# A change to a kernel

A Trainium2 kernel in raw Bass. Each change is traced through the code before it is run; then its result is given, and at the end why.

## The inputs

From the reference program:

~~~python
kernel_name = 'mk_adaln_ffn_d1_seqx_r4_86e2f0'
_drawn_inputs = setup_inputs
def setup_inputs(seed: int=0):
    np.random.seed(seed)
    _w = jnp.asarray
    def _rec_inputs():
        import jax
        import jax.numpy as jnp
        _rk = jax.random.key(seed)
        x = -7.109e-05 + 0.9999 * jax.random.normal(jax.random.fold_in(_rk, 1), (8, 256, 1024), jnp.float32)
        _lenS = 256 - jax.random.randint(jax.random.fold_in(_rk, 7), (8,), 0, max(1, 256 // 4) + 1, jnp.int32)
        _lenS2 = 256 - jax.random.randint(jax.random.fold_in(_rk, 8), (8,), 0, max(1, 256 // 4) + 1, jnp.int32)
        itok_B_0_15 = jax.random.randint(jax.random.fold_in(_rk, 11), (8,), 0, 16, jnp.int32)
        return (x, itok_B_0_15)
    x, itok_B_0_15 = _rec_inputs()
    def _L0_cond_setup():
        import jax, jax.numpy as jnp
        import numpy as np
        MAX_LORAS = 16
        IN, OUT = (1024, 1024)
        B, S = (8, 512)
        key = jax.random.key(seed)
        k1, k2, k3 = jax.random.split(key, 3)
        x = jax.random.normal(k1, (B, S, IN), dtype=jnp.float32)
        adapter_ids = jax.random.randint(k2, (B,), 0, MAX_LORAS)
        weight = jax.random.normal(k3, (MAX_LORAS, OUT, IN), dtype=jnp.float32) * 0.02
        return {'x': x, 'adapter_ids': adapter_ids, 'weight': weight}
    _L0_cond_all = _L0_cond_setup()
    _L0_cond_in = {k: v for k, v in _L0_cond_all.items() if k in ('weight',)}
    del _L0_cond_all
    def _L0_ffn_setup():
        import jax, jax.numpy as jnp
        import numpy as np
        B, L, H, Dh, M = (4, 512, 16, 64, 256)
        D = H * Dh
        key = jax.random.key(seed)
        kx, ku, kd, kp = jax.random.split(key, 4)
        x = jax.random.normal(kx, (B, L, D), dtype=jnp.float32)
        up = jax.random.normal(ku, (H, Dh, M), dtype=jnp.float32)
        down = jax.random.normal(kd, (H, M, Dh), dtype=jnp.float32)
        perm = jax.random.permutation(kp, D)
        return {'x': x, 'up': up, 'down': down, 'perm': perm}
    _L0_ffn_all = _L0_ffn_setup()
    _L0_ffn_in = {k: v for k, v in _L0_ffn_all.items() if k in ('up', 'down', 'perm')}
    del _L0_ffn_all
    return {'x': x, 'itok_B_0_15': itok_B_0_15, 'L0_cond_weight': _L0_cond_in['weight'], 'L0_ffn_up': _L0_ffn_in['up'], 'L0_ffn_down': _L0_ffn_in['down'], 'L0_ffn_perm': _L0_ffn_in['perm']}
def setup_inputs(seed=0):
    import zlib
    import numpy as np
    out = dict(_drawn_inputs(seed))
    spreads = {}
    factors = {}
    for name, (base, spread) in spreads.items():
        noise = np.random.default_rng([zlib.crc32(name.encode()), seed]).standard_normal(out[name].shape)
        drawn = base * np.exp(spread * noise) if base else spread * noise
        out[name] = jnp.asarray(drawn.astype(out[name].dtype))
    for name, factor in factors.items():
        out[name] = (out[name] * factor).astype(out[name].dtype)
    return out
~~~

## The kernel

This version passes the check below.

~~~python
from contextlib import ExitStack
import numpy as np
import concourse.bass as bass
from concourse import mybir
F32 = mybir.dt.float32
F32R = mybir.dt.float32r
I32 = mybir.dt.int32
ALU = mybir.AluOpType
ACT = mybir.ActivationFunctionType
P = 128
B, S, D = 8, 256, 1024
NW = 16
H, DH, M = 16, 64, 256
KT = D // P
OU = 256
OT = OU // P
LPB = D // OU
BC = 2
CH = B // BC
TOK = BC * S
LU = BC * LPB
FU = H // 2
MT = M // P
HALF = KT // 2
NL = B * LPB
NF = CH * FU
FIRST = [(0, 1), (1, 3), (3, 5), (5, KT)]
PIECES = len(FIRST)
X_BY_ACT = 3
X_AHEAD = 2
WARM = 4
WRAW, WS, XS = 4, 2, 2
YS, TG, SS, HS, XR = 4, 6, 2, 4, 9
PAIR, LEAD = 2, 6
L_GROUPS = NL // PAIR
PAIRS = NF // PAIR
GROUPS = PAIRS + LEAD + 1
UP_GROUPS = (4, 5)
UP_HEADS = FU // len(UP_GROUPS)
UP_AFTER, DOWN_AFTER = 7, 9
LATE = NF // 2
LATE_BLOCKS = {7: (0, 1), 8: (2, 3), 9: (4, 5, 6, 7)}
SPLIT_BLOCKS = (FU - 2, FU - 1)
def build(nc, x_cols, x_rows, x_late, w, up, down, perm, ids, out_rows, out_late):
    y_rows = nc.dram_tensor("y_rows", [CH * D, TOK], F32, kind="Internal").ap()
    ctx = ExitStack()
    with ctx:
        def sb(name, shape, dt):
            return ctx.enter_context(nc.sbuf_tensor(name, shape, dt))
        def pb(name, shape):
            return ctx.enter_context(nc.psum_tensor(name, shape, F32))
        def sem(name):
            return ctx.enter_context(nc.semaphore(name))
        table = sb("table", [P, 1], F32)
        idx = sb("idx", [P, CH, FU], I32)
        idx_late = sb("idx_late", [P, 2, FU], I32)
        w_raw = sb("w_raw", [P, WRAW, KT, OU], F32)
        w_hi = sb("w_hi", [P, WS, KT, OU], F32R)
        w_lo = sb("w_lo", [P, WS, KT, OU], F32R)
        x_raw = sb("x_raw", [P, KT, S], F32)
        x_pair = sb("x_pair", [P, XS, KT, 2, S], F32R)
        x_hi, x_lo = x_pair[:, :, :, 0, :], x_pair[:, :, :, 1, :]
        up_hi = sb("up_hi", [P, FU, M], F32R)
        up_lo = sb("up_lo", [P, FU, M], F32R)
        down_sb = sb("down_sb", [P, H, MT, DH], F32)
        y_out = sb("y_out", [P, YS, OT, S], F32)
        t_raw = sb("t_raw", [P, TG, TOK], F32)
        t_hi = sb("t_hi", [P, SS, TOK], F32R)
        t_lo = sb("t_lo", [P, SS, TOK], F32R)
        hidden = sb("hidden", [P, HS, MT, 2, TOK], F32)
        rows = sb("rows", [P, XR, TOK], F32)
        ones = rows[:, 0, :]
        late_rows = w_raw.rearrange("p w k o -> p (w k o)").rearrange("p (f t) -> p f t", t=2 * TOK)
        up_raw = hidden[:, 0, :, :, :].rearrange("p m h t -> p (m h t)").rearrange("p (f m) -> p f m", f=FU)
        ps = [pb(f"ps{i}", [P, 2, TOK]) for i in range(4)]
        perm_in = sem("perm_in")
        first_w_in = [[sem(f"first_w_in{g}_{n}") for n in range(PIECES)] for g in range(PAIR)]
        first_x_in = [sem(f"first_x_in{n}") for n in range(PIECES)]
        w_in = [sem(f"w_in{i}") for i in range(WRAW)]
        x_in = sem("x_in")
        up_in = sem("up_in")
        down_in = sem("down_in")
        y_parked = [sem(f"y_parked{i}") for i in range(YS)]
        t_in = [sem(f"t_in{i}") for i in range(TG)]
        rows_in = [sem(f"rows_in{i}") for i in range(XR)]
        late_rows_in = [sem(f"late_rows_in{i}") for i in range(FU)]
        out_written = [sem(f"out_written{i}") for i in range(XR)]
        late_out_written = sem("late_out_written")
        ones_set = sem("ones_set")
        first_w_hi = [sem(f"first_w_hi{g}") for g in range(PAIR)]
        first_w_lo = [sem(f"first_w_lo{g}") for g in range(PAIR)]
        first_x_hi = sem("first_x_hi")
        first_x_lo = sem("first_x_lo")
        idx_ready = sem("idx_ready")
        w_hi_done = sem("w_hi_done")
        w_lo_done = sem("w_lo_done")
        x_hi_done = sem("x_hi_done")
        x_lo_done = sem("x_lo_done")
        up_hi_done = sem("up_hi_done")
        up_lo_done = sem("up_lo_done")
        lora_done = sem("lora_done")
        y_summed = sem("y_summed")
        t_hi_done = sem("t_hi_done")
        t_lo_done = sem("t_lo_done")
        up_done = sem("up_done")
        gelu_done = sem("gelu_done")
        down_done = sem("down_done")
        added = sem("added")
        block = ctx.enter_context(nc.Block(no_gpsimd_drain=True))
        def late_half(f):
            return slice(f // FU % 2 * TOK, (f // FU % 2 + 1) * TOK)
        def row_place(f):
            return late_rows[:, f % FU, late_half(f)] if f >= LATE else rows[:, f % XR, :]
        def lora_of(j):
            return range(PAIR * j, PAIR * (j + 1)) if j < L_GROUPS else range(0)
        def up_of(j):
            return range(PAIR * (j - LEAD), PAIR * (j - LEAD + 1)) if 0 <= j - LEAD < PAIRS else range(0)
        def down_of(j):
            return range(PAIR * (j - LEAD - 1), PAIR * (j - LEAD)) if 0 <= j - LEAD - 1 < PAIRS else range(0)
        def up_banks(f, m):
            j = f // PAIR + LEAD
            return ps[2 * ((j + f) % 2) + m]
        def down_bank(f):
            j = f // PAIR + LEAD + 1
            return ps[2 * (j % 2)][:, f % 2, :]
        def y_bank(g, o):
            j = g // PAIR
            pair = g % PAIR if j == LEAD + 1 else 1 - g % PAIR
            return ps[2 * ((j + 1) % 2) + pair][:, o, :].rearrange("p (c s) -> p c s", c=2)
        def split_ahead(j):
            return L_GROUPS - 1 <= j and j + 1 - LEAD < PAIRS
        def w_landed(g):
            return 16 * (g // WRAW + (g % WRAW > 1))
        @block.sync
        def _(sp):
            def adapter_of(b):
                return sp.value_load(ids[0:1, b:b + 1], min_val=0, max_val=NW - 1)
            def w_rows(adapter, i, k):
                return w[bass.ds(adapter * LPB + i, 1), :, k, :].rearrange("a p k o -> (a p) k o")
            def load_w(g, adapter):
                if WRAW <= g < WRAW + PAIR:
                    sp.wait_ge(first_w_lo[g - WRAW], PIECES)
                elif g >= WRAW + PAIR:
                    sp.wait_ge(w_lo_done, 2 * (g - WRAW - PAIR + 1))
                sp.dma_start(w_raw[:, g % WRAW, :, :], w_rows(adapter, g % LPB, slice(0, KT))).then_inc(w_in[g % WRAW], 16)
            def load_x(b):
                if b == 1:
                    sp.wait_ge(first_x_lo, PIECES)
                else:
                    sp.wait_ge(x_lo_done, b - 1)
                sp.dma_start(x_raw[:, :, :], x_cols[b, :, :, :]).then_inc(x_in, 16)
            adapter = adapter_of(0)
            def load_first_w(g, n):
                k = slice(*FIRST[n])
                sp.dma_start(w_raw[:, g, k, :], w_rows(adapter, g, k)).then_inc(first_w_in[g][n], 16)
            for n in range(PIECES):
                load_first_w(0, n)
                if n + 1 >= X_BY_ACT and n + 1 < PIECES:
                    k = slice(*FIRST[n + 1])
                    sp.dma_start(x_raw[:, k, :], x_cols[0, :, k, :]).then_inc(first_x_in[n + 1], 16)
                if n > 0:
                    load_first_w(1, n - 1)
            load_first_w(1, PIECES - 1)
            for g in range(2, NL):
                if g % LPB == 0:
                    adapter = adapter_of(g // LPB)
                load_w(g, adapter)
                if g % LPB == 3 and g // LPB + 1 < B:
                    load_x(g // LPB + 1)
                if g == UP_AFTER:
                    sp.dma_start(up_raw[:, :, :], up).then_inc(up_in, 16)
                if g == DOWN_AFTER:
                    sp.dma_start(down_sb[:, :, :, :], down).then_inc(down_in, 16)
        @block.gpsimd
        def _(pool):
            pool.dma_start(idx[:, 0, :], perm).then_inc(perm_in, 16)
            pool.wait_ge(perm_in, 16)
            for chunk in range(1, CH):
                nc.gpsimd.tensor_scalar(idx[:, chunk, :], idx[:, 0, :], D * chunk, None, ALU.add).then_inc(idx_ready, 1)
            for half in range(2):
                nc.gpsimd.tensor_scalar(idx_late[:, half, :], idx[:, 0, :], 2, half, ALU.mult, ALU.add).then_inc(idx_ready, 1)
            pool.wait_ge(idx_ready, CH - 1 + 2)
            def rows_of(f):
                return bass.IndirectOffsetOnAxis(ap=idx[:, f // FU, f % FU:f % FU + 1], axis=0)
            def gather_t(f):
                chunk = f // FU
                if f % FU == 0:
                    for s in range(YS):
                        pool.wait_ge(y_parked[s], 16 * (LU // YS) * (chunk + 1))
                if f >= TG:
                    pool.wait_ge(t_lo_done, f - TG + 1)
                nc.gpsimd.indirect_dma_start(t_raw[:, f % TG, :], None, y_rows[0:D * (chunk + 1), :],
                                             rows_of(f)).then_inc(t_in[f % TG], 16)
            def gather_rows(f):
                if f >= XR:
                    pool.wait_ge(out_written[f % XR], 16 * (f // XR))
                nc.gpsimd.indirect_dma_start(row_place(f), None, x_rows, rows_of(f)).then_inc(rows_in[f % XR], 16)
            def block_rows(b):
                return bass.IndirectOffsetOnAxis(ap=idx[:, 0, b:b + 1], axis=0)
            def gather_late_rows(b):
                g = NL - WRAW + b // 2
                pool.wait_ge(w_lo_done, 2 * (g - PAIR + 1))
                nc.gpsimd.indirect_dma_start(late_rows[:, b, :], None, x_late, block_rows(b)).then_inc(late_rows_in[b], 16)
            def scatter(f):
                pool.wait_ge(added, f + 1)
                nc.gpsimd.indirect_dma_start(out_rows, rows_of(f), row_place(f), None).then_inc(out_written[f % XR], 16)
            def scatter_late(f):
                if f % FU in SPLIT_BLOCKS or f >= NF - FU:
                    pool.wait_ge(added, f + 1)
                if f % FU in SPLIT_BLOCKS:
                    half = bass.IndirectOffsetOnAxis(ap=idx_late[:, f // FU % 2, f % FU:f % FU + 1], axis=0)
                    nc.gpsimd.indirect_dma_start(out_late.rearrange("d (h t) -> (d h) t", h=2), half, row_place(f),
                                                 None).then_inc(late_out_written, 16)
                elif f >= NF - FU:
                    nc.gpsimd.indirect_dma_start(out_late, block_rows(f % FU), late_rows[:, f % FU, :],
                                                 None).then_inc(late_out_written, 16)
            for p in range(-2, PAIRS + 2):
                for f in (2 * p + 4, 2 * p + 5):
                    if f < NF:
                        gather_t(f)
                for f in (2 * p - 4, 2 * p - 3):
                    if 0 <= f < LATE:
                        scatter(f)
                    elif f >= LATE:
                        scatter_late(f)
                for f in (2 * p + 3, 2 * p + 4):
                    if 0 <= f < LATE:
                        gather_rows(f)
                for b in LATE_BLOCKS.get(p, ()):
                    gather_late_rows(b)
            for s in range(XR):
                pool.wait_ge(out_written[s], 16 * ((LATE - 1 - s) // XR + 1))
            pool.wait_ge(late_out_written, 16 * (FU + len(SPLIT_BLOCKS)))
        @block.scalar
        def _(act):
            def w_high(g):
                act.wait_ge(w_in[g % WRAW], w_landed(g))
                act.wait_ge(lora_done, OT * (g - WS + 1))
                for n in range(2):
                    k = slice(n * HALF, (n + 1) * HALF)
                    nc.scalar.activation(w_hi[:, g % WS, k, :], w_raw[:, g % WRAW, k, :], ACT.Copy).then_inc(w_hi_done, 1)
            def x_high(b):
                act.wait_ge(x_in, 16 * b)
                if b >= XS:
                    act.wait_ge(lora_done, OT * LPB * (b - XS + 1))
                nc.scalar.activation(x_hi[:, b % XS, :, :], x_raw[:, :, :], ACT.Copy).then_inc(x_hi_done, 1)
            def up_high(n):
                f = slice(n * UP_HEADS, (n + 1) * UP_HEADS)
                act.wait_ge(up_in, 16)
                nc.scalar.activation(up_hi[:, f, :], up_raw[:, f, :], ACT.Copy).then_inc(up_hi_done, 1)
            def y_park(g):
                row = (g // LU) * D + (g % LPB) * OU
                tok = (g // LPB % BC) * S
                act.wait_ge(y_summed, OT * (g + 1))
                act.dma_start(y_rows[row:row + OU, tok:tok + S].rearrange("(o p) s -> p o s", o=OT),
                              y_out[:, g % YS, :, :]).then_inc(y_parked[g % YS], 16)
            def t_high(f):
                act.wait_ge(t_in[f % TG], 16 * (f // TG + 1))
                if f >= SS:
                    act.wait_ge(up_done, MT * (f - SS + 1))
                nc.scalar.activation(t_hi[:, f % SS, :], t_raw[:, f % TG, :], ACT.Copy).then_inc(t_hi_done, 1)
            def gelu(f):
                if f == 0:
                    act.wait_ge(up_lo_done, len(UP_GROUPS))
                if f >= HS:
                    act.wait_ge(down_done, f - HS + 1)
                for m in range(MT):
                    act.wait_ge(up_done, MT * f + m + 1)
                    nc.scalar.activation(hidden[:, f % HS, m, :, :], up_banks(f, m)[:, :, :], ACT.Gelu).then_inc(gelu_done, 1)
            for n in range(X_BY_ACT):
                k = slice(*FIRST[n])
                act.dma_start(x_raw[:, k, :], x_cols[0, :, k, :]).then_inc(first_x_in[n], 16)
            def first_x_high(n):
                k = slice(*FIRST[n])
                act.wait_ge(first_x_in[n], 16)
                nc.scalar.activation(x_hi[:, 0, k, :], x_raw[:, k, :], ACT.Copy).then_inc(first_x_hi, 1)
            def first_w_high(g, n):
                k = slice(*FIRST[n])
                act.wait_ge(first_w_in[g][n], 16)
                nc.scalar.activation(w_hi[:, g, k, :], w_raw[:, g, k, :], ACT.Copy).then_inc(first_w_hi[g], 1)
            act.wait_ge(ones_set, 1)
            nc.scalar.activation(table[:, :], ones[:, 0:1], ACT.Gelu)
            for n in range(X_AHEAD):
                first_x_high(n)
            for n in range(PIECES):
                if n >= X_AHEAD:
                    first_x_high(n)
                first_w_high(0, n)
                if n > 0:
                    first_w_high(1, n - 1)
            first_w_high(1, PIECES - 1)
            for j in range(GROUPS):
                if j < L_GROUPS:
                    if PAIR * j % LPB == PAIR and PAIR * j // LPB + 1 < B:
                        x_high(PAIR * j // LPB + 1)
                    for f in up_of(j):
                        t_high(f)
                    if j + 1 < L_GROUPS:
                        w_high(PAIR * (j + 1))
                    y_park(PAIR * j)
                    if j in UP_GROUPS:
                        up_high(UP_GROUPS.index(j))
                    y_park(PAIR * j + 1)
                for f in up_of(j):
                    gelu(f)
                    if split_ahead(j):
                        t_high(f + PAIR)
                if j + 1 < L_GROUPS:
                    w_high(PAIR * (j + 1) + 1)
        @block.vector
        def _(dve):
            def w_low(g):
                for n in range(2):
                    k = slice(n * HALF, (n + 1) * HALF)
                    dve.wait_ge(w_hi_done, 2 * (g - PAIR) + n + 1)
                    nc.vector.tensor_tensor(w_lo[:, g % WS, k, :], w_raw[:, g % WRAW, k, :],
                                            w_hi[:, g % WS, k, :].bitcast(F32), ALU.subtract).then_inc(w_lo_done, 1)
            def x_low(b):
                dve.wait_ge(x_hi_done, b)
                nc.vector.tensor_tensor(x_lo[:, b % XS, :, :], x_raw[:, :, :], x_hi[:, b % XS, :, :].bitcast(F32),
                                        ALU.subtract).then_inc(x_lo_done, 1)
            def up_low(n):
                f = slice(n * UP_HEADS, (n + 1) * UP_HEADS)
                dve.wait_ge(up_hi_done, n + 1)
                nc.vector.tensor_tensor(up_lo[:, f, :], up_raw[:, f, :], up_hi[:, f, :].bitcast(F32),
                                        ALU.subtract).then_inc(up_lo_done, 1)
            def t_low(f):
                dve.wait_ge(t_hi_done, f + 1)
                nc.vector.tensor_tensor(t_lo[:, f % SS, :], t_raw[:, f % TG, :], t_hi[:, f % SS, :].bitcast(F32),
                                        ALU.subtract).then_inc(t_lo_done, 1)
            def y_sum(g):
                if g >= YS:
                    dve.wait_ge(y_parked[g % YS], 16 * (g // YS))
                for o in range(OT):
                    dve.wait_ge(lora_done, OT * g + o + 1)
                    nc.vector.tensor_reduce(y_out[:, g % YS, o, :], y_bank(g, o).rearrange("p c s -> p s c"),
                                            mybir.AxisListType.X, ALU.add).then_inc(y_summed, 1)
            def add_x(f):
                if f >= LATE:
                    dve.wait_ge(late_rows_in[f % FU], 16)
                else:
                    dve.wait_ge(rows_in[f % XR], 16 * (f // XR + 1))
                dve.wait_ge(down_done, f + 1)
                nc.vector.tensor_tensor(row_place(f), down_bank(f), row_place(f), ALU.add).then_inc(added, 1)
            def first_x_low(n):
                k = slice(*FIRST[n])
                dve.wait_ge(first_x_hi, n + 1)
                nc.vector.tensor_tensor(x_lo[:, 0, k, :], x_raw[:, k, :], x_hi[:, 0, k, :].bitcast(F32),
                                        ALU.subtract).then_inc(first_x_lo, 1)
            def first_w_low(g, n):
                k = slice(*FIRST[n])
                dve.wait_ge(first_w_hi[g], n + 1)
                nc.vector.tensor_tensor(w_lo[:, g, k, :], w_raw[:, g, k, :], w_hi[:, g, k, :].bitcast(F32),
                                        ALU.subtract).then_inc(first_w_lo[g], 1)
            nc.vector.memset(ones, 1.0).then_inc(ones_set, 1)
            for n in range(X_AHEAD):
                first_x_low(n)
            for n in range(PIECES):
                if n >= X_AHEAD:
                    first_x_low(n)
                first_w_low(0, n)
                if n > 0:
                    first_w_low(1, n - 1)
            first_w_low(1, PIECES - 1)
            for j in range(GROUPS):
                if j > 0:
                    for f in down_of(j - 1):
                        add_x(f)
                if j < L_GROUPS:
                    if j > 0:
                        w_low(PAIR * j + 1)
                    if PAIR * j % LPB == PAIR and PAIR * j // LPB + 1 < B:
                        x_low(PAIR * j // LPB + 1)
                    for f in up_of(j):
                        t_low(f)
                    y_sum(PAIR * j)
                    if up_of(j):
                        y_sum(PAIR * j + 1)
                    if j + 1 < L_GROUPS:
                        w_low(PAIR * (j + 1))
                    if j in UP_GROUPS:
                        up_low(UP_GROUPS.index(j))
                    if not up_of(j):
                        y_sum(PAIR * j + 1)
                if split_ahead(j):
                    for f in up_of(j):
                        t_low(f + PAIR)
            for f in down_of(GROUPS - 1):
                add_x(f)
        @block.tensor
        def _(pe):
            def warm():
                pe.wait_ge(ones_set, 1)
                for n in range(WARM):
                    nc.tensor.matmul(ps[0][:, 1, :], ones[:, 0:P], ones, start=True, stop=True)
            def first_lora_piece(g, n):
                ks = range(*FIRST[n])
                pe.wait_ge(first_x_lo, n + 1)
                pe.wait_ge(first_w_hi[g], n + 1)
                for o in range(OT):
                    col = slice(o * P, (o + 1) * P)
                    for k in ks:
                        nc.tensor.matmul(y_bank(g, o), w_hi[:, g, k, col], x_pair[:, 0, k, :, :], start=(k == 0), stop=False)
                pe.wait_ge(first_w_lo[g], n + 1)
                for o in range(OT):
                    col = slice(o * P, (o + 1) * P)
                    for k in ks:
                        last = nc.tensor.matmul(y_bank(g, o)[:, 0, :], w_lo[:, g, k, col], x_hi[:, 0, k, :], start=False, stop=(k == KT - 1))
                    if n == PIECES - 1:
                        last.then_inc(lora_done, 1)
            def lora_unit(g):
                b, ws = g // LPB, g % WS
                xs = b % XS
                if g % LPB == 0:
                    pe.wait_ge(x_lo_done, b)
                j = g // PAIR
                if g >= 2 * PAIR:
                    pe.wait_ge(y_summed, OT * PAIR * (j - 1))
                if j == LEAD + 1:
                    pe.wait_ge(gelu_done, g % PAIR + 1)
                elif g % PAIR == 0 and up_of(j - 1):
                    pe.wait_ge(gelu_done, MT * (up_of(j - 1)[0] + 1))
                if g % PAIR == 1 and down_of(j - 1):
                    pe.wait_ge(added, down_of(j - 1)[-1] + 1)
                for o in range(OT):
                    col = slice(o * P, (o + 1) * P)
                    acc = y_bank(g, o)
                    for k in range(KT):
                        if o == 0 and k % HALF == 0:
                            pe.wait_ge(w_lo_done, 2 * (g - PAIR) + k // HALF + 1)
                        nc.tensor.matmul(acc, w_hi[:, ws, k, col], x_pair[:, xs, k, :, :], start=(k == 0), stop=False)
                        last = nc.tensor.matmul(acc[:, 0, :], w_lo[:, ws, k, col], x_hi[:, xs, k, :], start=False, stop=(k == KT - 1))
                    last.then_inc(lora_done, 1)
            def up_unit(f):
                j, ts = f // PAIR + LEAD, f % SS
                if f == 0:
                    pe.wait_ge(up_lo_done, len(UP_GROUPS))
                    pe.wait_ge(y_summed, OT * PAIR * j)
                pe.wait_ge(t_lo_done, f + 1)
                if f % PAIR == 1:
                    if f > 2 * PAIR:
                        pe.wait_ge(added, f - PAIR - 1)
                    if j < L_GROUPS:
                        pe.wait_ge(y_summed, OT * PAIR * (j + 1))
                for m in range(MT):
                    col = slice(m * P, (m + 1) * P)
                    if f % PAIR == 0 and f > 0:
                        pe.wait_ge(gelu_done, MT * (f - 1) + m + 1)
                    if f % PAIR == 1 and f > PAIR:
                        pe.wait_ge(gelu_done, MT * (f - 3) + m + 1)
                    acc = up_banks(f, m)
                    for h in range(2):
                        own = slice(h * DH, (h + 1) * DH)
                        nc.tensor.matmul(acc[:, h, :], up_hi[own, f % FU, col], t_hi[own, ts, :], start=True, stop=False)
                    for h in range(2):
                        own = slice(h * DH, (h + 1) * DH)
                        nc.tensor.matmul(acc[:, h, :], up_hi[own, f % FU, col], t_lo[own, ts, :], start=False, stop=False)
                    for h in range(2):
                        own = slice(h * DH, (h + 1) * DH)
                        last = nc.tensor.matmul(acc[:, h, :], up_lo[own, f % FU, col], t_hi[own, ts, :], start=False, stop=True)
                    last.then_inc(up_done, 1)
            def down_unit(f):
                if f == 0:
                    pe.wait_ge(down_in, 16)
                if f % PAIR == 0:
                    j = f // PAIR + LEAD + 1
                    last_read = MT * up_of(j)[0] + 1 if up_of(j) else MT * NF
                    pe.wait_ge(gelu_done, last_read)
                acc = down_bank(f)
                for m in range(MT):
                    for h in range(2):
                        last = nc.tensor.matmul(acc[h * DH:(h + 1) * DH, :], down_sb[:, 2 * (f % FU) + h, m, :],
                                                hidden[:, f % HS, m, h, :], start=(m == 0), stop=(m == MT - 1))
                last.then_inc(down_done, 1)
            warm()
            for n in range(PIECES):
                first_lora_piece(0, n)
                if n > 0:
                    first_lora_piece(1, n - 1)
            first_lora_piece(1, PIECES - 1)
            for j in range(GROUPS):
                if j > 0:
                    for g in lora_of(j):
                        lora_unit(g)
                for f in up_of(j):
                    up_unit(f)
                for f in down_of(j):
                    down_unit(f)
def kernel(x, itok_B_0_15, L0_cond_weight, L0_ffn_up, L0_ffn_down, L0_ffn_perm):
    import concourse.bacc as bacc
    from concourse.bass_utils import run_bass_kernel_spmd
    x, w = np.asarray(x), np.asarray(L0_cond_weight)
    up, down = np.asarray(L0_ffn_up), np.asarray(L0_ffn_down)
    perm, ids = np.asarray(L0_ffn_perm), np.asarray(itok_B_0_15)
    arrays = {
        "x_cols": x.reshape(B, S, KT, P).transpose(0, 3, 2, 1),
        "x_rows": x.reshape(CH, BC, S, D)[:CH // 2].transpose(0, 3, 1, 2).reshape(CH // 2 * D, TOK),
        "x_late": x.reshape(CH, BC, S, D)[CH // 2:].transpose(3, 0, 1, 2).reshape(D, 2 * TOK),
        "w": w.reshape(NW * LPB, OU, KT, P).transpose(0, 3, 2, 1),
        "up": up.reshape(FU, 2, DH, M).transpose(1, 2, 0, 3).reshape(P, FU, M),
        "down": down.reshape(H, MT, P, DH).transpose(2, 0, 1, 3),
        "perm": perm.reshape(FU, P).T,
        "ids": ids.reshape(1, B),
    }
    arrays = {n: np.ascontiguousarray(a) for n, a in arrays.items()}
    nc = bacc.Bacc("TRN2", target_bir_lowering=False, num_devices=1)
    aps = [nc.dram_tensor(n, a.shape, mybir.dt.from_np(a.dtype), kind="ExternalInput").ap() for n, a in arrays.items()]
    out_rows = nc.dram_tensor("out_rows", [CH // 2 * D, TOK], F32, kind="ExternalOutput").ap()
    out_late = nc.dram_tensor("out_late", [D, 2 * TOK], F32, kind="ExternalOutput").ap()
    build(nc, *aps, out_rows, out_late)
    got = run_bass_kernel_spmd(nc, [arrays], core_ids=[0]).results[0]
    rows = got["out_rows"].reshape(CH // 2, D, BC, S).transpose(0, 2, 3, 1)
    late = got["out_late"].reshape(D, CH // 2, BC, S).transpose(1, 2, 3, 0)
    return np.ascontiguousarray(np.concatenate([rows, late])).reshape(B, S, D)
~~~

## The check

Each version is built for the chip and then run in the instruction-level simulator with its race detector on. The run must end, and the outputs must be finite and agree with the reference within bounds. A version can fail by a data race, a semaphore race, a deadlock, NaN or inf, wrong values, a read of memory that it has not written, or a refusal by the build. The simulator fills memory that was never written with NaN and refuses most reads of bytes that still belong to an earlier tile.

## Change 1, to the kernel above

~~~diff
--- before.py
+++ after.py
@@ -28,6 +28,8 @@
 PIECES = len(FIRST)
 X_BY_ACT = 3
 X_AHEAD = 2
+HALF_PIECE = 2
+LAST_PAIR = 1
 WARM = 4
 WRAW, WS, XS = 4, 2, 2
 YS, TG, SS, HS, XR = 4, 6, 2, 4, 9
@@ -98,6 +100,7 @@
         x_lo_done = sem("x_lo_done")
         up_hi_done = sem("up_hi_done")
         up_lo_done = sem("up_lo_done")
+        first_half_done = sem("first_half_done")
         lora_done = sem("lora_done")
         y_summed = sem("y_summed")
         t_hi_done = sem("t_hi_done")
@@ -129,6 +132,12 @@
             return ps[2 * ((j + 1) % 2) + pair][:, o, :].rearrange("p (c s) -> p c s", c=2)
         def split_ahead(j):
             return L_GROUPS - 1 <= j and j + 1 - LEAD < PAIRS
+        def token_parts(f):
+            return (slice(0, S), slice(S, TOK)) if f == NF - 1 else (slice(0, TOK),)
+        def down_place(f, n):
+            if n == 1:
+                return ps[LAST_PAIR][:, 0, 0:S]
+            return down_bank(f)[:, token_parts(f)[0]]
         def w_landed(g):
             return 16 * (g // WRAW + (g % WRAW > 1))
         @block.sync
@@ -233,12 +242,18 @@
             pool.wait_ge(late_out_written, 16 * (FU + len(SPLIT_BLOCKS)))
         @block.scalar
         def _(act):
+            def w_high_half(g, n):
+                act.wait_ge(w_in[g % WRAW], w_landed(g))
+                if g == PAIR and n == 0:
+                    act.wait_ge(first_half_done, 1)
+                else:
+                    act.wait_ge(lora_done, OT * (g - WS + 1))
+                k = slice(n * HALF, (n + 1) * HALF)
+                nc.scalar.activation(w_hi[:, g % WS, k, :], w_raw[:, g % WRAW, k, :], ACT.Copy).then_inc(w_hi_done, 1)
             def w_high(g):
-                act.wait_ge(w_in[g % WRAW], w_landed(g))
-                act.wait_ge(lora_done, OT * (g - WS + 1))
                 for n in range(2):
-                    k = slice(n * HALF, (n + 1) * HALF)
-                    nc.scalar.activation(w_hi[:, g % WS, k, :], w_raw[:, g % WRAW, k, :], ACT.Copy).then_inc(w_hi_done, 1)
+                    if g > PAIR or n == 1:
+                        w_high_half(g, n)
             def x_high(b):
                 act.wait_ge(x_in, 16 * b)
                 if b >= XS:
@@ -267,9 +282,11 @@
                 for m in range(MT):
                     act.wait_ge(up_done, MT * f + m + 1)
                     nc.scalar.activation(hidden[:, f % HS, m, :, :], up_banks(f, m)[:, :, :], ACT.Gelu).then_inc(gelu_done, 1)
-            for n in range(X_BY_ACT):
+            def load_first_x(n):
                 k = slice(*FIRST[n])
                 act.dma_start(x_raw[:, k, :], x_cols[0, :, k, :]).then_inc(first_x_in[n], 16)
+            for n in range(X_AHEAD):
+                load_first_x(n)
             def first_x_high(n):
                 k = slice(*FIRST[n])
                 act.wait_ge(first_x_in[n], 16)
@@ -282,6 +299,9 @@
             nc.scalar.activation(table[:, :], ones[:, 0:1], ACT.Gelu)
             for n in range(X_AHEAD):
                 first_x_high(n)
+                if n == 0:
+                    for later in range(X_AHEAD, X_BY_ACT):
+                        load_first_x(later)
             for n in range(PIECES):
                 if n >= X_AHEAD:
                     first_x_high(n)
@@ -289,6 +309,7 @@
                 if n > 0:
                     first_w_high(1, n - 1)
             first_w_high(1, PIECES - 1)
+            w_high_half(PAIR, 0)
             for j in range(GROUPS):
                 if j < L_GROUPS:
                     if PAIR * j % LPB == PAIR and PAIR * j // LPB + 1 < B:
@@ -309,12 +330,15 @@
                     w_high(PAIR * (j + 1) + 1)
         @block.vector
         def _(dve):
+            def w_low_half(g, n):
+                k = slice(n * HALF, (n + 1) * HALF)
+                dve.wait_ge(w_hi_done, 2 * (g - PAIR) + n + 1)
+                nc.vector.tensor_tensor(w_lo[:, g % WS, k, :], w_raw[:, g % WRAW, k, :],
+                                        w_hi[:, g % WS, k, :].bitcast(F32), ALU.subtract).then_inc(w_lo_done, 1)
             def w_low(g):
                 for n in range(2):
-                    k = slice(n * HALF, (n + 1) * HALF)
-                    dve.wait_ge(w_hi_done, 2 * (g - PAIR) + n + 1)
-                    nc.vector.tensor_tensor(w_lo[:, g % WS, k, :], w_raw[:, g % WRAW, k, :],
-                                            w_hi[:, g % WS, k, :].bitcast(F32), ALU.subtract).then_inc(w_lo_done, 1)
+                    if g > PAIR or n == 1:
+                        w_low_half(g, n)
             def x_low(b):
                 dve.wait_ge(x_hi_done, b)
                 nc.vector.tensor_tensor(x_lo[:, b % XS, :, :], x_raw[:, :, :], x_hi[:, b % XS, :, :].bitcast(F32),
@@ -340,8 +364,10 @@
                     dve.wait_ge(late_rows_in[f % FU], 16)
                 else:
                     dve.wait_ge(rows_in[f % XR], 16 * (f // XR + 1))
-                dve.wait_ge(down_done, f + 1)
-                nc.vector.tensor_tensor(row_place(f), down_bank(f), row_place(f), ALU.add).then_inc(added, 1)
+                for n, tok in enumerate(token_parts(f)):
+                    dve.wait_ge(down_done, f + n + 1)
+                    last = nc.vector.tensor_tensor(row_place(f)[:, tok], down_place(f, n), row_place(f)[:, tok], ALU.add)
+                last.then_inc(added, 1)
             def first_x_low(n):
                 k = slice(*FIRST[n])
                 dve.wait_ge(first_x_hi, n + 1)
@@ -362,6 +388,7 @@
                 if n > 0:
                     first_w_low(1, n - 1)
             first_w_low(1, PIECES - 1)
+            w_low_half(PAIR, 0)
             for j in range(GROUPS):
                 if j > 0:
                     for f in down_of(j - 1):
@@ -408,6 +435,8 @@
                         last = nc.tensor.matmul(y_bank(g, o)[:, 0, :], w_lo[:, g, k, col], x_hi[:, 0, k, :], start=False, stop=(k == KT - 1))
                     if n == PIECES - 1:
                         last.then_inc(lora_done, 1)
+                if g == 0 and n == HALF_PIECE:
+                    last.then_inc(first_half_done, 1)
             def lora_unit(g):
                 b, ws = g // LPB, g % WS
                 xs = b % XS
@@ -466,12 +495,13 @@
                     j = f // PAIR + LEAD + 1
                     last_read = MT * up_of(j)[0] + 1 if up_of(j) else MT * NF
                     pe.wait_ge(gelu_done, last_read)
-                acc = down_bank(f)
-                for m in range(MT):
-                    for h in range(2):
-                        last = nc.tensor.matmul(acc[h * DH:(h + 1) * DH, :], down_sb[:, 2 * (f % FU) + h, m, :],
-                                                hidden[:, f % HS, m, h, :], start=(m == 0), stop=(m == MT - 1))
-                last.then_inc(down_done, 1)
+                for n, tok in enumerate(token_parts(f)):
+                    acc = down_place(f, n)
+                    for m in range(MT):
+                        for h in range(2):
+                            last = nc.tensor.matmul(acc[h * DH:(h + 1) * DH, :], down_sb[:, 2 * (f % FU) + h, m, :],
+                                                    hidden[:, f % HS, m, h, tok], start=(m == 0), stop=(m == MT - 1))
+                    last.then_inc(down_done, 1)
             warm()
             for n in range(PIECES):
                 first_lora_piece(0, n)
~~~

### Trace

1. Hunks in order.
- Constants `HALF_PIECE = 2`, `LAST_PAIR = 1`; new semaphore `first_half_done`.
- `token_parts`, `down_place`: unit f = NF-1 = 31 is split into token halves; half 1 goes to `ps[1][:, 0, 0:S]`.
- ACT `w_high_half`: for g = 2, n = 0 the wait on `lora_done` becomes a wait on `first_half_done`; touches `w_hi[:, 0, 0:4, :]`.
- ACT x loads: pieces 0 and 1 first, piece 2 after `first_x_high(0)`; `x_raw`, `first_x_in`.
- ACT calls `w_high_half(2, 0)` before the group loop.
- DVE `w_low_half`, with `w_low_half(2, 0)` before the loop; `w_lo[:, 0, 0:4, :]`.
- DVE `add_x`: two adds for f = 31; `down_done`, `added`.
- PE: `first_half_done` incremented in `first_lora_piece(0, 2)`.
- PE `down_unit`: two groups for f = 31, two `down_done` increments.

2. Constants: KT = 8, HALF = 4, OT = 2, NL = 32, NF = 32, L_GROUPS = 16, PAIRS = 16, GROUPS = 23, TOK = 512, S = 256. Each `ps[i]` is [128, 2, 512] fp32, two banks.

3. Does the early `w_hi` write overwrite bytes that PE still reads? `w_high_half(2, 0)` writes slot 2 % 2 = 0, k 0..3. PE reads slot 0 in `first_lora_piece(0, n)`: k 0; k 1,2; k 3,4; k 5..7. So k 0..3 is last read in piece n = 2 = HALF_PIECE. After the loops `last` is the o = 1, k = 4 `w_lo` matmul, the final one of the piece. The Trainium skill, "TensorE: Matmul & The Clock Gate", states that matmuls start and end in program order, so one increment on the last matmul covers the earlier ones. That matmul carries no other increment, because `lora_done` is attached only at n = 3. Piece 3 reads k 5..7, disjoint from the write. `act.wait_ge(first_half_done, 1)` closes this.

4. Does DVE still read those `w_hi` bytes? `first_w_low(0, 0..2)` reads `w_hi[:, 0, 0:5]`. PE's `pe.wait_ge(first_w_lo[0], 3)` stands before the matmul that increments `first_half_done`, so those reads are finished. The earlier ACT writes to the same bytes, `first_w_high(0, 0..2)`, are ordered through `pe.wait_ge(first_w_hi[0], 3)` on the same chain.

5. Source of that copy: `w_raw[:, 2]`. `w_landed(2)` = 16·(0 + 1) = 16 on `w_in[2]`. SP's `load_w(2)` has no wait, so the DMA is issued whatever ACT does.

6. `w_low_half(2, 0)` waits `w_hi_done >= 1` and writes `w_lo[:, 0, 0:4]`. PE's reads of these bytes end with piece (0, 2), and `w_hi_done` = 1 follows `first_half_done`. DVE's own earlier writes there were seen by PE through `first_w_lo[0] >= 3`. The write is ordered.

7. Counts. ACT order is now (2,0) before the loop, then `w_high(2)` with n = 1 only, then `w_high(3)` with both halves: `w_hi_done` goes 1, 2, 3, 4, matching `2*(g-2)+n+1`. DVE runs (2,0), then `w_low(2)` with n = 1 at j = 0, then `w_low(3)` at j = 1: `w_lo_done` goes 1, 2, 3, 4. For a middle unit, g = 10, both halves run with waits 17 and 18. For g = 31 the waits are 59 and 60. Half (2,1) writes k 4..7 and waits `lora_done >= 2`, both increments of piece (0, 3). SP's `load_w(6)` waits `w_lo_done >= 2` for slot 2, still both halves. The repeated waits in the second half of later units ask for values already met.

8. Can the early calls form a cycle? `first_half_done` needs `first_x_lo >= 3`, `first_w_hi[0] >= 3`, `first_w_lo[0] >= 3`, and PE's earlier pieces (1,0), (1,1)-order needs `first_w_*[1]`. All these producers stand before the new calls on ACT and DVE. No producer waits on the new calls.

9. Moved x load. Piece 2 is issued after `first_x_high(0)`. The DMA writes `x_raw[:, 3:5]`; the neighbouring activations read k 0 and k 1,2. `first_x_high(2)` waits `first_x_in[2] >= 16` later on the same queue, after the issue. SP still loads only piece 3 (`n + 1 >= 3`). Each piece is loaded once.

10. Last unit, banks. `down_bank(31)`: j = 15 + 7 = 22, `ps[0][:, 1, :]`; half 0 uses columns 0:256. `down_bank(30)` is `ps[0][:, 0, :]`. Half 1 uses `ps[1][:, 0, 0:256]`, another bank. Who used `ps[1]` last? `up_banks(f, m)` is `ps[2*((j+f)%2)+m]`. For f = 30, j = 21, (51 % 2) = 1, giving ps[2], ps[3]. For f = 31, (52 % 2) = 0, giving ps[0], ps[1]. So `gelu(31)` with m = 1 reads `ps[1]`, and it is increment number 64 of `gelu_done`. In `down_unit(30)`, j = 22, `up_of(22)` is empty (22 - 6 = 16 is not below 16), so `last_read = MT * NF` = 64. That wait precedes `down_unit(31)` on PE, so the read of `ps[1]` is complete before the new write. The same wait covers `hidden[:, 3]`.

11. Other users of `ps[1]`: `down_bank` only uses ps[0] and ps[2], so no `add_x` read it before. `y_bank` reads end at `y_summed` = 64, which `up_unit` at j = 15 waits for (`OT*PAIR*16`). No concurrent reader remains.

12. Bank conflicts in the tail. DVE `add_x(30)` reads ps[0] bank 0 while PE writes ps[0] bank 1 or ps[1] bank 0. The first add of f = 31 waits `down_done >= 32` and reads ps[0] bank 1 while PE writes ps[1] bank 0. The second waits `>= 33`, after the final matmul. Increments come from PE alone: 31 units give 31, then 32 and 33. Every overlapping pair sits in different banks.

13. Accumulation bits. In each half `start=(m == 0)` is set for h = 0 (partitions 0..63) and h = 1 (64..127). The Trainium skill, "PSUM — Partial Sum Buffer", states that the first matmul clears bits for its bank only on the quadrants it writes, so the two groups do not disturb each other. The operands are `hidden[:, 3, m, h, tok]` [128, 256] moving, output [64, 256] fp32 within one bank. Both halves write all 128 partitions of the columns that DVE reads.

14. The two adds on DVE. For f = 31 `row_place` is `late_rows[:, 7, 512:1024]`; the halves are columns 512:768 and 768:1024, each with one PSUM input and matching [128, 256] shapes. They touch disjoint bytes. Only the second increments `added` to 32, on which `scatter_late(31)` waits before reading all 512 columns. Is the first add covered? The Trainium skill, "PSUM — Partial Sum Buffer", states that the VectorE queue is strict FIFO and that an engine-attached increment fires on completion. Its warning about same-engine staleness concerns a following op reading the previous one's output, which does not occur here. The reader is a DMA on another queue, released by the completion of the later add in that FIFO. How the detector credits the unsignalled first add is not shown by the printed lines.

15. Values: for f < 31 `token_parts` gives the full slice, so nothing changes. For f = 31 tokens 0:256 and 256:512 each meet their own residual columns. No memory is added.

16. Weighing. No certain fault was found. The riskiest new access is ACT's early write of `w_hi[:, 0, 0:4]`, closed by `act.wait_ge(first_half_done, 1)`; next is the write to `ps[1]`, closed by `pe.wait_ge(gelu_done, last_read)` at 64. The remaining doubt is the first add of f = 31, covered only by the increment on the second, which would surface as a data race. The version is expected to pass.

Verdict before the run: it passes the check (chance of passing: 85 in 100).

### Result

The version passed the check. It also gave the right result on a Trainium2 chip.

## Why change 1 passed

A near version failed with a data race:

~~~text
PsumBankConflict: PSUM bank conflict (core 0): DVE READ(ps0) and the earlier PE WRITE(ps0) both use PSUM bank 1, partitions 0-31, and nothing orders them: the earlier instruction is PE instruction #1543 and engine DVE is only synchronized with PE instructions through #1540.
Prior Instruction I-3652 :  PE Matmult out=[dt.float32@ps0_set+768:[[1024, 64], [1, 256]]] in=[dt.float32@hidden_set+7424:[[8192, 128], [1, 256]], dt.float32@down_sb_set+1856:[[2048, 128], [1, 64]]] start_tensor_calc=False stop_tensor_calc=True tile_size=(128, 64) tile_position=(0, 0) 
[cut]
~~~

From that version to this one:

~~~diff
--- before.py
+++ after.py
@@ -30,4 +30,5 @@
 X_AHEAD = 2
 HALF_PIECE = 2
+LAST_PAIR = 1
 WARM = 4
 WRAW, WS, XS = 4, 2, 2
@@ -134,4 +135,8 @@
         def token_parts(f):
             return (slice(0, S), slice(S, TOK)) if f == NF - 1 else (slice(0, TOK),)
+        def down_place(f, n):
+            if n == 1:
+                return ps[LAST_PAIR][:, 0, 0:S]
+            return down_bank(f)[:, token_parts(f)[0]]
         def w_landed(g):
             return 16 * (g // WRAW + (g % WRAW > 1))
@@ -362,5 +367,5 @@
                 for n, tok in enumerate(token_parts(f)):
                     dve.wait_ge(down_done, f + n + 1)
-                    last = nc.vector.tensor_tensor(row_place(f)[:, tok], down_bank(f)[:, tok], row_place(f)[:, tok], ALU.add)
+                    last = nc.vector.tensor_tensor(row_place(f)[:, tok], down_place(f, n), row_place(f)[:, tok], ALU.add)
                 last.then_inc(added, 1)
             def first_x_low(n):
@@ -491,9 +496,9 @@
                     last_read = MT * up_of(j)[0] + 1 if up_of(j) else MT * NF
                     pe.wait_ge(gelu_done, last_read)
-                acc = down_bank(f)
-                for tok in token_parts(f):
+                for n, tok in enumerate(token_parts(f)):
+                    acc = down_place(f, n)
                     for m in range(MT):
                         for h in range(2):
-                            last = nc.tensor.matmul(acc[h * DH:(h + 1) * DH, tok], down_sb[:, 2 * (f % FU) + h, m, :],
+                            last = nc.tensor.matmul(acc[h * DH:(h + 1) * DH, :], down_sb[:, 2 * (f % FU) + h, m, :],
                                                     hidden[:, f % HS, m, h, tok], start=(m == 0), stop=(m == MT - 1))
                     last.then_inc(down_done, 1)
~~~

The weak spot is the split of the last unit, f = 31. The first add waits only `down_done >= 32`, so it reads PSUM while PE still writes the second half. The Trainium skill, "PSUM — Partial Sum Buffer", gives the rule: two engines on one bank × quadrant collide, even on disjoint columns. The message applies the same rule.

In the near version both halves lay in `down_bank(31)` = `ps[0][:, 1, :]`. The message names the write: `ps0_set+768` is 512 + 256, the second half of bank 1. `hidden_set+7424` is 3·2048 + 1024 + 256: slot 3, m = 1, h = 0, tokens from 256. DVE was synchronized through #1540, likely the last matmul of half 0, and #1543 is then the third matmul of half 1. The DVE read is likely the first add. Before the split, the single add waited for the unit's last matmul.

Here `down_place(f, 1)` returns `ps[LAST_PAIR][:, 0, 0:S]`, another bank. Its last reader is `gelu(31)` with m = 1, increment 64 of `gelu_done`, and `pe.wait_ge(gelu_done, last_read)` in `down_unit(30)` waits for 64. The second add waits for 33, after the final matmul. The early `w_hi` write over k 0..3 is closed by `act.wait_ge(first_half_done, 1)`; a version without that wait is not run.

The trace in hindsight. Steps 10 and 12 decided it: half 1 goes to `ps[1]`, free once `gelu_done` reaches 64, and the first add overlaps only writes to another bank.

Step 8 is false in "PE's earlier pieces (1,0), (1,1)": PE runs (0,0), (0,1), (1,0), (0,2), (1,1), so only (1,0) of unit 1 precedes the increment of `first_half_done`. The conclusion of no cycle stands.

Step 14 left open how the detector treats the first add of f = 31, which has no increment of its own. The simulator reported no race there, and the chip run gave the right result. Step 16 ranked the `ps[1]` write second, though the near version failed at that split.

To carry over. When one matmul output is split into column parts so that another engine reads the first part while TensorE writes the next, check that the parts lie in different PSUM banks or quadrants. Check also that a wait on TensorE covers the last reader of the borrowed bank.
